# A change to a kernel

A Trainium2 kernel in raw Bass. Each change is traced through the code before it is run; then its result is given, and at the end why.

## The inputs

From the reference program:

~~~python
kernel_name = 'mk_conv_preact_d1_conv_nchw256_ec19a6'
_drawn_inputs = setup_inputs
def setup_inputs(seed: int = 0):
    np.random.seed(seed)
    _w = jnp.asarray
    def _rec_inputs():
        import jax
        import jax.numpy as jnp
        _gk = jax.random.key(seed)
        x = -0.0002422 + 1 * jax.random.normal(jax.random.fold_in(_gk, 1), (16, 256, 80, 80), jnp.float32)
        return x
    x = _rec_inputs()
    def _L0_conv_setup():
        import jax, jax.numpy as jnp
        import numpy as np
        NUM_HEADS = 8
        key = jax.random.key(seed)
        ks = jax.random.split(key, 6)
        B, C, H, W = (16, 256, 80, 80)
        N = H * W
        x = jax.random.normal(ks[0], (B, C, H, W), dtype=jnp.float32)
        qkv_w = jax.random.normal(ks[1], (3 * C, C), dtype=jnp.float32) * C ** (-0.5)
        qkv_b = jax.random.normal(ks[2], (3 * C,), dtype=jnp.float32) * 0.02
        pos_enc = jax.random.normal(ks[3], (1, N, C), dtype=jnp.float32) * 0.02
        proj_w = jax.random.normal(ks[4], (C, C), dtype=jnp.float32) * C ** (-0.5)
        proj_b = jax.random.normal(ks[5], (C,), dtype=jnp.float32) * 0.02
        return {'x': x, 'qkv_w': qkv_w, 'qkv_b': qkv_b, 'pos_enc': pos_enc, 'proj_w': proj_w, 'proj_b': proj_b}
    _L0_conv_all = _L0_conv_setup()
    _L0_conv_in = {k: v for k, v in _L0_conv_all.items() if k in ('qkv_w', 'qkv_b', 'pos_enc', 'proj_w', 'proj_b', )}
    del _L0_conv_all
    return {
        "x": x,
        "L0_conv_qkv_w": _L0_conv_in["qkv_w"],
        "L0_conv_qkv_b": _L0_conv_in["qkv_b"],
        "L0_conv_pos_enc": _L0_conv_in["pos_enc"],
        "L0_conv_proj_w": _L0_conv_in["proj_w"],
        "L0_conv_proj_b": _L0_conv_in["proj_b"],
    }
def setup_inputs(seed=0):
    import zlib
    import numpy as np
    out = dict(_drawn_inputs(seed))
    spreads = {}
    factors = {'L0_conv_pos_enc': 8.0, 'L0_conv_proj_b': 2.705}
    for name, (base, spread) in spreads.items():
        noise = np.random.default_rng([zlib.crc32(name.encode()), seed]).standard_normal(out[name].shape)
        drawn = base * np.exp(spread * noise) if base else spread * noise
        out[name] = jnp.asarray(drawn.astype(out[name].dtype))
    for name, factor in factors.items():
        out[name] = (out[name] * factor).astype(out[name].dtype)
    return out
~~~

## The kernel

This version passes the check below. Parts that the changes do not touch are left out, as marked.

~~~python
from contextlib import ExitStack
import numpy as np
import concourse.bass as bass
from concourse import mybir
B, C, H, W = 16, 256, 80, 80
N = H * W
HEADS = 8
HD = C // HEADS
P = 128
CC = C // P
GROUP = C // 32
BLK = 512
HALF = BLK // 2
TILES = HALF // P
HEAD = N % BLK
NBLK = 1 + N // BLK
NHB = N // HALF
HPC = P // HD
SLOTS = 22
EARLY = SLOTS - NBLK
GRP0 = 7
WIN = 4 * (GRP0 - 1)
STATS_AT = (5, 6, 7, 8)
INVERT_AT = (3, 4)
PRIME, PRIME_DMA = 3, 16
GN_EPS = 1e-5
Z_EPS = 1e-6
def build(nc, x, wqk_d, wv_d, pw_d, bq_d, bk_d, bv_d, pb_d, pos, ident_d, gavg_d, hmask_d, bmask_d, esel_d, posb_d, y):
    F32 = mybir.dt.float32
    F32R = mybir.dt.float32r
    ALU = mybir.AluOpType
    ACT = mybir.ActivationFunctionType
    ctx = ExitStack()
    with ctx:
        def sb(name, shape, dt=F32):
            return ctx.enter_context(nc.sbuf_tensor(name, shape, dt))
        def ps(name, shape):
            return ctx.enter_context(nc.psum_tensor(name, shape, F32))
        def sem(name):
            return ctx.enter_context(nc.semaphore(name))
        ring = sb("ring", [P, SLOTS, CC, BLK])
# ... lines 42 to 47 left out
        posb = sb("posb", [P, 2, TILES * C])
        kacc = sb("kacc", [P, TILES, C])
        wqk = sb("wqk", [P, 2, CC, 2 * C], F32R)
        wv = sb("wv", [P, CC, C])
# ... lines 52 to 75 left out
        gvar = sb("gvar", [P, CC])
        gtmp = sb("gtmp", [P, CC])
        rstd = sb("rstd", [P, CC])
        psG = ps("psG", [P, CC, BLK])
        psT = ps("psT", [P, 2, BLK])
        psK = ps("psK", [P, 2, BLK])
        psQ = ps("psQ", [P, 2, BLK])
        w_loaded = sem("w_loaded")
        x_first = [sem(f"x_first{i}") for i in range(4)]
        pos_raw = [sem(f"pos_raw{i}") for i in range(2)]
        pos_added = sem("pos_added")
        pos_stored = [sem(f"pos_stored{i}") for i in range(2)]
        x_loaded = sem("x_loaded")
        pos_loaded = sem("pos_loaded")
        stored = sem("stored")
        w_high = sem("w_high")
        bvm_ready = sem("bvm_ready")
        bpb_done = sem("bpb_done")
        setup_done = sem("setup_done")
        stats_done = sem("stats_done")
        gn_step = sem("gn_step")
# ... lines 97 to 107 left out
        xtl_ready = sem("xtl_ready")
        kt_ready = sem("kt_ready")
        kr_ready = sem("kr_ready")
        kh_ready = sem("kh_ready")
# ... lines 112 to 130 left out
        zb_done = sem("zb_done")
        u_ready = sem("u_ready")
        uh_ready = sem("uh_ready")
        ul_ready = sem("ul_ready")
        o_done = sem("o_done")
        out_ready = sem("out_ready")
        wqk_raw = q[:, 0, 0:CC * 2 * C].rearrange("p (c n) -> p c n", c=CC)
        esel_raw = q[:, 0, 2048:2048 + GRP0 * CC * P].rearrange("p (j n) -> p j n", n=P)
        bvm = q[:, 1, 0:CC * P].rearrange("p (c n) -> p c n", c=CC)
        bk_b = ring[:, SLOTS - 1, 0, :]
        PIECES, PH = 5, NHB // 5
        piece = [ring[:, NBLK + 3 * i:NBLK + 3 * i + 3, :, :].rearrange("p s c n -> p (s c n)")[:, 0:PH * HALF * CC]
                 for i in range(2)]
        def start(t):
            return HEAD + (t - 1) * BLK
        def slot(b, t):
            return (NBLK * b + t) % SLOTS
        def cols(t, n):
            return bass.ds(0 if n == HEAD else start(t), n)
        block = ctx.enter_context(nc.Block())
        primed = [xtl_ready, kt_ready, out_ready, t_done, xh_ready, xl_ready, kacc_done, kl_ready, g_done, o_done]
        primed_dma = [x_loaded, stored]
        @block.sync
        def _(sp):
            smalls = [(wqk_raw, wqk_d.rearrange("c p n -> p c n")), (esel_raw, esel_d), (wv[:], wv_d.rearrange("c p n -> p c n")),
                      (pw[:], pw_d.rearrange("c p n -> p c n")), (ident[:], ident_d), (gavg[:], gavg_d),
                      (bmask[:], bmask_d), (hmask[:], hmask_d), (bq[:], bq_d), (bv[:], bv_d), (pb[:], pb_d)]
            def load_piece(k):
                if k >= 2:
                    sp.wait_ge(pos_stored[k % 2], 16 * (k // 2))
                src = pos[k * PH * HALF:(k + 1) * PH * HALF, :].rearrange("(g p) n -> p g n", p=P)
                sp.dma_start(piece[k % 2].rearrange("p (g n) -> p g n", n=C), src).then_inc(pos_raw[k % 2], 16)
            def store_piece(k):
                sp.wait_ge(pos_added, k + 1)
                dst = posb_d[k * PH:(k + 1) * PH].rearrange("h p n -> p h n")
                sp.dma_start(dst, piece[k % 2].rearrange("p (h n) -> p h n", n=TILES * C)).then_inc(pos_stored[k % 2], 16)
            for i in range(TILES):
                sp.dma_start(bk_b[:, i * C:(i + 1) * C], bk_d.partition_broadcast(P)).then_inc(w_loaded, 16)
            load_piece(0)
            load_piece(1)
            for dst, src in smalls:
                sp.dma_start(dst, src).then_inc(w_loaded, 16)
            def load_x(b, t, n):
                return sp.dma_start(ring[:, slot(b, t), :, 0:n],
                                    x[b, :, :, cols(t, n)].rearrange("c p n -> p c n"))
            for t in range(NBLK):
                if t >= 4:
                    sp.wait_ge(x_first[t % 4], 16 * (t // 4))
                load_x(0, t, HEAD if t == 0 else BLK).then_inc(x_first[t % 4], 16)
                if t % 3 == 2 and t < 12:
                    store_piece(t // 3)
                    if t // 3 + 2 < PIECES:
                        load_piece(t // 3 + 2)
            store_piece(PIECES - 1)
            sp.wait_ge(pos_stored[0], 16 * 3)
            sp.wait_ge(pos_stored[1], 16 * 2)
            def load_pos_at(b, h, parity):
                sp.wait_ge(kt_ready, PRIME + NHB * b + h - 1)
                sp.wait_ge(pos_loaded, (16 * NHB) * b + 16 * h)
                sp.dma_start(posb[:, parity, :], posb_d[h, :, :]).then_inc(pos_loaded, 16)
            def load_next_x(b, t, n):
                sp.wait_ge(x_loaded, PRIME_DMA + 16 * (NBLK * b + t))
                load_x(b + 1, t, n).then_inc(x_loaded, 16)
            def store_y(b, t, n):
                sp.wait_ge(out_ready, PRIME + CC * (NBLK * b + t + 1))
                sp.wait_ge(stored, PRIME_DMA + (16 * NBLK) * b + 16 * t)
                sp.dma_start(y[b, :, :, cols(t, n)].rearrange("c p n -> p c n"),
                             ring[:, slot(b, t), :, 0:n]).then_inc(stored, 16)
            def batch(b, last):
                def pos_pair(i):
                    load_pos_at(b, 2 * i + 2, 0)
                    load_pos_at(b, 2 * i + 3, 1)
                with sp.Fori(0, NBLK - 1 - EARLY) as i:
                    pos_pair(i)
                if not last:
                    sp.wait_ge(stored, PRIME_DMA + 16 * NBLK * b)
                    load_next_x(b, 0, HEAD)
                with sp.Fori(0, EARLY - 1) as i:
                    load_pos_at(b, 2 * i + NHB - 1 - 2 * (EARLY - 1), 0)
                    load_pos_at(b, 2 * i + NHB - 2 * (EARLY - 1), 1)
                    if not last:
                        load_next_x(b, i + 1, BLK)
                load_pos_at(b, NHB - 1, 0)
                store_y(b, 0, HEAD)
                with sp.Fori(0, (NBLK - EARLY) // 2) as i:
                    for s in (1, 2):
                        store_y(b, 2 * i + s, BLK)
                        if not last:
                            load_next_x(b, 2 * i + s + EARLY - 1, BLK)
                if not last:
                    sp.wait_ge(ml_ready, b + 1)
                    for h in range(2):
                        sp.wait_ge(pos_loaded, 16 * (NHB * (b + 1) + h))
                        sp.dma_start(posb[:, h, :], posb_d[h, :, :]).then_inc(pos_loaded, 16)
                with sp.Fori((NBLK - EARLY) // 2, 6) as i:
                    for s in (1, 2):
                        store_y(b, 2 * i + s, BLK)
            for h in range(2):
                sp.dma_start(posb[:, h, :], posb_d[h, :, :]).then_inc(pos_loaded, 16)
                sp.wait_ge(pos_loaded, 16 * (h + 1))
            with sp.Fori(0, B - 1) as b:
                batch(b, False)
            batch(B - 1, True)
            sp.wait_ge(stored, PRIME_DMA + 16 * NBLK * B)
        @block.tensor
        def _(pe):
            mm = nc.tensor.matmul
            def gn_group_mean(b):
                pe.wait_ge(gn_step, 10 * b + 1)
                mm(psT[:, 0, 0:CC], gavg[:], mv[:, :, 0], start=True, stop=True).then_inc(gn_mean, 1)
            def gn_group_var(b):
                pe.wait_ge(gn_step, 10 * b + 4)
                mm(psT[:, 0, 0:CC], gavg[:], gvar[:], start=True, stop=True).then_inc(gn_var, 1)
            pe.wait_ge(bvm_ready, 1)
            for c in range(CC):
                last = mm(psK[:, 0, c * C:(c + 1) * C], bvm[:, c, :], pw[:, c, :], start=True, stop=True)
            last.then_inc(bpb_done, 1)
            gn_group_mean(0)
            gn_group_var(0)
            pe.wait_ge(setup_done, 1)
            def transpose_and_k(b, h, par, hp, tok):
                n = NHB * b + h
                pe.wait_ge(xh_ready, PRIME + n + 1)
                pe.wait_ge(xl_ready, PRIME + n + 1)
                if not (isinstance(h, int) and h == 0):
                    pe.wait_ge(xtl_ready, PRIME + n - 1)
                for i in range(TILES):
                    for c in range(CC):
                        last = nc.tensor.transpose(psT[:, hp, i * C + c * P:i * C + (c + 1) * P],
                                                   xn[:, hp, c, i * P:(i + 1) * P], ident[:])
                last.then_inc(t_done, 1)
                if isinstance(h, int) and h == 0:
                    pe.wait_ge(out_ready, PRIME + CC * (NBLK * b - 1))
                else:
                    pe.wait_ge(kt_ready, PRIME + n - 1)
                for i in range(TILES):
                    s = tok + i * P
                    terms = [(c, a, w) for c in range(CC) for a, w in ((0, 0), (0, 1), (1, 0))]
# ... lines 269 to 271 left out
                last.then_inc(k_done, 1)
            def gram(b, h, hp, stop=False):
                n = NHB * b + h
                pe.wait_ge(xtl_ready, PRIME + n + 1)
                pe.wait_ge(kl_ready, PRIME + n + 1)
                for i in range(TILES):
                    for c in range(CC):
                        mm(psG[:, c, :], xt[:, hp, 0, i, c * P:(c + 1) * P], kk[:, hp, i, :, :],
                           start=False, stop=False)
                        last = mm(psG[:, c, C:2 * C], xt[:, hp, 1, i, c * P:(c + 1) * P], kk[:, hp, i, 0, :],
                                  start=False, stop=stop and i == TILES - 1)
                last.then_inc(g_done, 1)
            def query(b, t, par, n, m):
                if n == HEAD:
                    pe.wait_ge(out_ready, PRIME + CC * NBLK * b)
                else:
                    pe.wait_ge(q_saved, CC * (NBLK * b + t) + m - 1)
                terms = [(c, a, w) for c in range(CC) for w, a in ((0, 0), (0, 1), (1, 0))]
                for j, (c, a, w) in enumerate(terms):
                    last = mm(psQ[:, m, 0:n], wqk[:, w, c, m * P:(m + 1) * P], hl[:, par, a, c, 0:n],
                              start=(j == 0), stop=(j == len(terms) - 1))
                last.then_inc(q_done, 1)
            def denominators(g, lo, hi):
                blocks = list(range(GRP0)) if g == 0 else list(range(GRP0, NBLK))
                for t in blocks[lo:hi]:
                    for half in range(TILES if t else 1):
                        s = (start(t) if t else 0) + half * HALF
                        for c in range(CC):
                            w = WIN + 64 - 4 * (t - blocks[0]) - 64 * half
                            last = mm(psT[:, g, 0:HALF], swin[:, c, w:w + P], q[:, c, s:s + HALF],
                                      start=(t == blocks[0] and half == 0 and c == 0),
                                      stop=(t == blocks[-1] and half == 1 and c == CC - 1))
                if hi == len(blocks):
                    last.then_inc(den_done, 1)
            def spread_z(b, t):
                n = BLK if t else HEAD
                g = 0 if t < GRP0 else 1
                if t in (0, GRP0):
                    pe.wait_ge(zl_ready, 2 * b + g + 1)
                if t:
                    pe.wait_ge(u_ready, NBLK * b + t)
                for c in range(CC):
                    last = mm(psG[:, c, 0:n], esel[:, (t - g * GRP0) * CC + c, :], zhl[:, g, 0:n],
                              start=True, stop=True)
                last.then_inc(zb_done, 1)
            def output(b, t):
# ... lines 318 to 327 left out
                for m in range(CC):
# ... lines 329 to 331 left out
                    last.then_inc(o_done, 1)
            def batch(b, last_batch):
                transpose_and_k(b, 0, 1, 0, 0)
                for c in range(CC):
# ... lines 336 to 338 left out
                def step(t, par):
                    transpose_and_k(b, 2 * t - 1, par, 1, 0)
                    gram(b, 2 * t - 2, 0)
                    pe.wait_ge(xl_ready, PRIME + NHB * b + 2 * t + 1)
                    query(b, t, par, BLK, 0)
                    transpose_and_k(b, 2 * t, par, 0, HALF)
                    gram(b, 2 * t - 1, 1)
                    query(b, t, par, BLK, 1)
# ... lines 347 to 356 left out
                query(b, t, 1, BLK, 1)
                pe.wait_ge(kacc_done, PRIME + NHB * (b + 1))
                for c in range(CC):
                    for i in range(TILES):
# ... lines 361 to 399 left out
        def _(dve):
            v = nc.vector
            def x_stats(b, t, n):
                for c in range(CC):
                    last = v.bn_stats(stats[:, c, t, :], ring[:, slot(b, t), c, 0:n])
                last.then_inc(stats_done, 1)
            def gn_channels(b):
                dve.wait_ge(stats_done, NBLK * (b + 1))
                v.tensor_copy(landing[:], stats[:, 0, 0, 0:2])
                for c in range(CC):
                    last = v.bn_aggr(mv[:, c, :], stats[:, c, :, :].rearrange("p t s -> p (t s)"))
                last.then_inc(gn_step, 1)
            def gn_offsets(b):
                dve.wait_ge(gn_mean, b + 1)
                dve.wait_ge(gn_step, 10 * b + 1)
                v.tensor_copy(gmean[:], psT[:, 0, 0:CC])
                v.tensor_tensor(gdev[:], mv[:, :, 0], psT[:, 0, 0:CC], ALU.subtract).then_inc(gn_step, 1)
                dve.wait_ge(gn_step, 10 * b + 2)
                v.tensor_tensor(gtmp[:], gdev[:], gdev[:], ALU.mult).then_inc(gn_step, 1)
                dve.wait_ge(gn_step, 10 * b + 3)
                v.tensor_tensor(gvar[:], gtmp[:], mv[:, :, 1], ALU.add).then_inc(gn_step, 1)
            def gn_rstd(b):
                dve.wait_ge(gn_var, b + 1)
                v.tensor_scalar(gvar[:], psT[:, 0, 0:CC], GN_EPS, None, ALU.add).then_inc(gn_step, 1)
                dve.wait_ge(gn_sqrt, b + 1)
                v.reciprocal(rstd[:], gtmp[:]).then_inc(gn_step, 1)
                dve.wait_ge(gn_step, 10 * b + 6)
                v.tensor_tensor(gdev[:], rstd[:], rstd[:], ALU.mult).then_inc(gn_step, 1)
                dve.wait_ge(gn_step, 10 * b + 7)
                v.tensor_tensor(gdev[:], gdev[:], gvar[:], ALU.mult).then_inc(gn_step, 1)
                dve.wait_ge(gn_step, 10 * b + 8)
                v.tensor_scalar(gdev[:], gdev[:], -0.5, 1.5, ALU.mult, ALU.add).then_inc(gn_step, 1)
                dve.wait_ge(gn_step, 10 * b + 9)
                v.tensor_tensor(rstd[:], rstd[:], gdev[:], ALU.mult).then_inc(gn_step, 1)
                dve.wait_ge(gn_step, 10 * b + 10)
            def normalise(b, t, h, hp, tok):
                n = NHB * b + h
                if isinstance(h, int) and h == 0:
                    if not (isinstance(b, int) and b == 0):
                        dve.wait_ge(t_done, PRIME + n)
                        dve.wait_ge(xh_ready, PRIME + n)
                        dve.wait_ge(xl_ready, PRIME + n)
                else:
                    dve.wait_ge(t_done, PRIME + n - 1)
                    dve.wait_ge(xh_ready, PRIME + n - 1)
                    dve.wait_ge(xl_ready, PRIME + n - 1)
                for c in range(CC):
                    last = v.tensor_scalar(xn[:, hp, c, :], ring[:, slot(b, t), c, tok:tok + HALF],
                                           gmean[:, c:c + 1], rstd[:, c:c + 1], ALU.subtract, ALU.mult)
                last.then_inc(xn_ready, 1)
            def key_rest(b, h, hp, between=lambda: None):
                n = NHB * b + h
                dve.wait_ge(k_done, n + 1)
                dve.wait_ge(pos_loaded, 16 * (n + 1))
                dve.wait_ge(kacc_done, PRIME + n)
                dve.wait_ge(kl_ready, PRIME + n)
                v.tensor_tensor(kt[:], psK[:, hp, :], posb[:, hp, :], ALU.add).then_inc(kt_ready, 1)
                dve.wait_ge(xth_ready, n + 1)
                v.tensor_tensor(xt[:, hp, 1, :, :].rearrange("p i n -> p (i n)"), psT[:, hp, :],
                                xt[:, hp, 0, :, :].rearrange("p i n -> p (i n)"), ALU.subtract).then_inc(xtl_ready, 1)
                between()
                dve.wait_ge(kh_ready, n + 1)
                v.tensor_tensor(kk[:, hp, :, 1, :], kt[:].rearrange("p (i n) -> p i n", i=TILES), kk[:, hp, :, 0, :],
                                ALU.subtract).then_inc(kl_ready, 1)
            def invert(b, g, lo, hi):
                dve.wait_ge(zt_step, 7 * b + 3 * g + 1)
                v.reciprocal(kt[:, lo:hi], kt[:, lo:hi]).then_inc(zt_step, 1)
            def z_low(b, g):
                dve.wait_ge(zh_ready, 2 * b + g + 1)
                v.tensor_tensor(zhl[64:128, g, :], kt[0:64, :], zhl[0:64, g, :], ALU.subtract).then_inc(zl_ready, 1)
            def scale_q(b, t, n):
                dve.wait_ge(zb_done, NBLK * b + t + 1)
                v.tensor_tensor(q[:, :, cols(t, n)], q[:, :, cols(t, n)], psG[:, :, 0:n], ALU.mult).then_inc(u_ready, 1)
            def residual(b, t, n, psO):
                for m in range(CC):
                    dve.wait_ge(o_done, PRIME + CC * (NBLK * b + t) + m + 1)
                    xs = ring[:, slot(b, t), m, 0:n]
                    v.scalar_tensor_tensor(out=xs, in0=psO[:, m, 0:n], scalar=pb[:, m:m + 1], in1=xs,
                                           op0=ALU.add, op1=ALU.add).then_inc(out_ready, 1)
            v.memset(ones[:], 1.0)
            v.memset(zeps[:], Z_EPS)
            v.memset(kacc[:], 0.0).then_inc(kacc_zero, 1)
            v.memset(swin[:], 0.0)
            v.memset(zeros[:].bitcast(F32), 0.0)
            dve.wait_ge(w_loaded, 16 * 13)
            for c in range(CC):
                last = v.tensor_scalar(bvm[:, c, :], bmask[:], bv[:, c:c + 1], None, ALU.mult)
            last.then_inc(bvm_ready, 1)
            v.tensor_copy(esel[:], esel_raw)
            v.tensor_copy(wqk[:, 0, :, :], wqk_raw).then_inc(w_high, 1)
            dve.wait_ge(w_high, 1)
            v.tensor_tensor(wqk[:, 1, :, :], wqk_raw, wqk[:, 0, :, :], ALU.subtract)
            dve.wait_ge(bpb_done, 1)
            v.tensor_copy(bpb[:].rearrange("p c n -> p (c n)"), psK[:, 0, :]).then_inc(setup_done, 1)
            for k in range(PIECES):
                dve.wait_ge(pos_raw[k % 2], 16 * (k // 2 + 1))
                for h in range(PH):
                    seg = piece[k % 2][:, h * TILES * C:(h + 1) * TILES * C]
                    last = v.tensor_tensor(seg, seg, bk_b, ALU.add)
                last.then_inc(pos_added, 1)
            for t in range(NBLK):
                dve.wait_ge(x_first[t % 4], 16 * (t // 4 + 1))
                x_stats(0, t, BLK if t else HEAD)
            gn_channels(0)
            gn_offsets(0)
            gn_rstd(0)
            normalise(0, 0, 0, 0, 0)
            def batch(b, last_batch):
                def pair(t, with_stats):
                    key_rest(b, 2 * t - 2, 0, lambda: normalise(b, t, 2 * t, 0, HALF))
                    if isinstance(t, int) and t == NBLK - 1:
                        key_rest(b, 2 * t - 1, 1)
                    else:
                        key_rest(b, 2 * t - 1, 1, lambda: normalise(b, t + 1, 2 * t + 1, 1, 0))
                    if with_stats:
                        dve.wait_ge(x_loaded, PRIME_DMA + 16 * (NBLK * b + t - NBLK + EARLY + 1))
                        x_stats(b + 1, t - NBLK + EARLY, BLK)
                normalise(b, 1, 1, 1, 0)
                with dve.Fori(0, 2) as i:
                    pair(2 * i + 1, False)
                    pair(2 * i + 2, False)
                if not last_batch:
                    dve.wait_ge(x_loaded, PRIME_DMA + 16 * (NBLK * b + 1))
                    x_stats(b + 1, 0, HEAD)
                with dve.Fori(2, 5) as i:
                    pair(2 * i + 1, not last_batch)
                    pair(2 * i + 2, not last_batch)
                pair(NBLK - 2, not last_batch)
                pair(NBLK - 1, not last_batch)
                key_rest(b, NHB - 1, 0)
                dve.wait_ge(ksum_done, b + 1)
                v.tensor_copy(ksc[:], psK[:, 0, 0:CC]).then_inc(ksc_ready, 1)
                dve.wait_ge(ksc_ready, b + 1)
                for c in range(CC):
                    s = WIN + 64 + 32 * c
                    last = v.tensor_scalar(swin[:, c, s:s + HPC], hmask[:], ksc[:, c:c + 1], None, ALU.mult)
                last.then_inc(swin_ready, 1)
                v.memset(kacc[:], 0.0).then_inc(kacc_zero, 1)
                gt = posb[:, 0, :].rearrange("p (c n) -> p c n", c=CC)
                dve.wait_ge(gl_copied, b + 1)
                v.tensor_tensor(gt, psG[:, :, 0:C], gt, ALU.add).then_inc(gt_ready, 1)
                dve.wait_ge(kv_done, b + 1)
                for c in range(CC):
                    last = v.tensor_tensor(posb[:, 1, c * P:(c + 1) * P], psK[:, 1, c * P:(c + 1) * P], bmask[:], ALU.mult)
                last.then_inc(kvm_ready, 1)
                dve.wait_ge(m_done, b + 1)
                for c in range(CC):
                    last = v.scalar_tensor_tensor(out=posb[:, 0, c * C:(c + 1) * C], in0=bpb[:, c, :], scalar=ksc[:, c:c + 1],
                                                  in1=psQ[:, 0, c * C:(c + 1) * C], op0=ALU.mult, op1=ALU.add)
                last.then_inc(m_sum, 1)
                dve.wait_ge(mh_ready, b + 1)
                v.tensor_tensor(mhl[:, 1, :, :].rearrange("p c n -> p (c n)"), posb[:, 0, :],
                                mhl[:, 0, :, :].rearrange("p c n -> p (c n)"), ALU.subtract).then_inc(ml_ready, 1)
                invert(b, 0, 0, HALF)
                z_low(b, 0)
                scale_q(b, 0, HEAD)
                scale_q(b, 1, BLK)
                for t in range(2, NBLK):
                    scale_q(b, t, BLK)
                    residual(b, t - 2, BLK if t > 2 else HEAD, psK if t % 2 else psQ)
                    if t in INVERT_AT:
                        k = INVERT_AT.index(t)
                        invert(b, 1, k * HALF // 2, (k + 1) * HALF // 2)
                    if t == INVERT_AT[-1] + 1:
                        z_low(b, 1)
                    if not last_batch:
                        if t in STATS_AT:
                            k = EARLY + STATS_AT.index(t)
                            dve.wait_ge(x_loaded, PRIME_DMA + 16 * (NBLK * b + k + 1))
                            x_stats(b + 1, k, BLK)
                        if t == 9:
                            gn_channels(b + 1)
                        if t == 10:
                            gn_offsets(b + 1)
                        if t == 11:
                            gn_rstd(b + 1)
                        if t == 12:
                            normalise(b + 1, 0, 0, 0, 0)
                residual(b, NBLK - 2, BLK, psK)
                residual(b, NBLK - 1, BLK, psQ)
            with dve.Fori(0, B - 1) as b:
                batch(b, False)
            batch(B - 1, True)
        @block.scalar
        def _(act):
            a = nc.scalar.activation
            def gn_root(b):
                act.wait_ge(gn_step, 10 * b + 5)
                a(gtmp[:], gvar[:], ACT.Sqrt).then_inc(gn_sqrt, 1)
            def xn_high(b, h, par, hp, tok, free):
                act.wait_ge(xn_ready, NHB * b + h + 1)
                free(act)
                a(hl[:, par, 0, :, tok:tok + HALF], xn[:, hp, :, :], ACT.Copy).then_inc(xh_ready, 1)
            def rest(b, h, hp):
                n = NHB * b + h
                act.wait_ge(t_done, PRIME + n + 1)
                if isinstance(h, int) and h == 0:
                    act.wait_ge(g_done, PRIME + n)
                else:
                    act.wait_ge(g_done, PRIME + n - 1)
                a(xt[:, hp, 0, :, :].rearrange("p i n -> p (i n)"), psT[:, hp, :], ACT.Copy).then_inc(xth_ready, 1)
                act.wait_ge(kt_ready, PRIME + n + 1)
                a(kt[:], kt[:], ACT.Relu).then_inc(kr_ready, 1)
                act.wait_ge(kr_ready, n + 1)
                a(kk[:, hp, :, 0, :], kt[:].rearrange("p (i n) -> p i n", i=TILES), ACT.Copy).then_inc(kh_ready, 1)
            def save_q(b, t, n, m):
                act.wait_ge(q_done, CC * (NBLK * b + t) + m + 1)
                a(q[:, m, cols(t, n)], psQ[:, m, 0:n], ACT.Relu, bias=bq[:, m:m + 1]).then_inc(q_saved, 1)
            def block_free(b, t):
                return lambda eng: eng.wait_ge(q_done, CC * (NBLK * b + t - 1))
            def phase_free(b, k):
                return lambda eng: eng.wait_ge(o_done, PRIME + CC * (NBLK * b + k))
            def z_eps(b, g):
                act.wait_ge(den_done, 2 * b + g + 1)
                if g:
                    act.wait_ge(zl_ready, 2 * b + 1)
                a(kt[:, 0:HALF], psT[:, g, 0:HALF], ACT.Identity, bias=zeps[:, 0:1]).then_inc(zt_step, 1)
            def z_high(b, g):
                done = 7 * b + (6 if g else 2)
                act.wait_ge(zt_step, done)
                a(kt[0:64, HALF:BLK], kt[64:128, 0:HALF], ACT.Copy).then_inc(zt_step, 1)
                act.wait_ge(zt_step, done + 1)
                a(zhl[0:64, g, :], kt[0:64, :], ACT.Copy).then_inc(zh_ready, 1)
            def u_high(b, t, n, buf):
                act.wait_ge(u_ready, NBLK * b + t + 1)
                if not (isinstance(t, int) and t < 3):
                    act.wait_ge(o_done, PRIME + CC * (NBLK * b + t - 2))
                a(ubuf[buf][:, 0, :, 0:n], q[:, :, cols(t, n)], ACT.Copy).then_inc(uh_ready, 1)
            gn_root(0)
            xn_high(0, 0, 1, 0, 0, lambda eng: None)
            def batch(b, last_batch):
                xn_high(b, 1, 0, 1, 0, phase_free(b, 0))
                rest(b, 0, 0)
                save_q(b, 0, HEAD, 0)
                save_q(b, 0, HEAD, 1)
                def step(t, par):
                    xn_high(b, 2 * t, par, 0, HALF, lambda eng: None)
                    rest(b, 2 * t - 1, 1)
                    save_q(b, t, BLK, 0)
                    xn_high(b, 2 * t + 1, 1 - par, 1, 0, block_free(b, t + 1))
                    rest(b, 2 * t, 0)
                    save_q(b, t, BLK, 1)
                with act.Fori(0, 5) as i:
                    step(2 * i + 1, 0)
                    step(2 * i + 2, 1)
                step(NBLK - 2, 0)
                xn_high(b, NHB - 1, 1, 0, HALF, lambda eng: None)
                rest(b, NHB - 2, 1)
                rest(b, NHB - 1, 0)
                save_q(b, NBLK - 1, BLK, 0)
                save_q(b, NBLK - 1, BLK, 1)
                act.wait_ge(g_done, PRIME + NHB * (b + 1))
                act.wait_ge(kt_ready, PRIME + NHB * (b + 1))
                a(posb[:, 0, :].rearrange("p (c n) -> p c n", c=CC), psG[:, :, C:2 * C], ACT.Copy).then_inc(gl_copied, 1)
                act.wait_ge(m_sum, b + 1)
                a(mhl[:, 0, :, :].rearrange("p c n -> p (c n)"), posb[:, 0, :], ACT.Copy).then_inc(mh_ready, 1)
                z_eps(b, 0)
                z_high(b, 0)
                u_high(b, 0, HEAD, 0)
                z_eps(b, 1)
                for t in (1, 2, 3, 4):
                    u_high(b, t, BLK, t % 3)
                z_high(b, 1)
                u_high(b, 5, BLK, 2)
                u_high(b, 6, BLK, 0)
                for t in (7, 8, 9, 10):
                    u_high(b, t, BLK, t % 3)
                if not last_batch:
                    gn_root(b + 1)
                u_high(b, 11, BLK, 2)
                u_high(b, 12, BLK, 0)
                if not last_batch:
                    xn_high(b + 1, 0, 1, 0, 0, phase_free(b, NBLK - 2))
            with act.Fori(0, B - 1) as b:
                batch(b, False)
            batch(B - 1, True)
        @block.gpsimd
        def _(pool):
            g = nc.gpsimd
            def xn_low(b, h, par, hp, tok):
                pool.wait_ge(xh_ready, PRIME + NHB * b + h + 1)
                g.tensor_tensor(hl[:, par, 1, :, tok:tok + HALF], xn[:, hp, :, :], hl[:, par, 0, :, tok:tok + HALF],
                                ALU.subtract).then_inc(xl_ready, 1)
            def key_sum(b, h):
                n = NHB * b + h
                pool.wait_ge(kr_ready, n + 1)
                pool.wait_ge(kacc_zero, b + 1)
                pool.wait_ge(kacc_done, PRIME + n)
                g.tensor_tensor(kacc[:].rearrange("p i n -> p (i n)"), kacc[:].rearrange("p i n -> p (i n)"), kt[:],
                                ALU.add).then_inc(kacc_done, 1)
            def u_low(b, t, n, buf):
                pool.wait_ge(uh_ready, NBLK * b + t + 1)
                g.tensor_tensor(ubuf[buf][:, 1, :, 0:n], q[:, :, cols(t, n)], ubuf[buf][:, 0, :, 0:n],
                                ALU.subtract).then_inc(ul_ready, 1)
            for s in primed:
                pool.sem_inc(s, PRIME)
            for s in primed_dma:
                pool.sem_inc(s, PRIME_DMA)
            xn_low(0, 0, 1, 0, 0)
            def batch(b, last_batch):
                with pool.Fori(0, 6) as i:
                    for s in (1, 2):
                        t = 2 * i + s
                        par = (s + 1) % 2
                        xn_low(b, 2 * t - 1, par, 1, 0)
                        key_sum(b, 2 * t - 2)
                        xn_low(b, 2 * t, par, 0, HALF)
                        key_sum(b, 2 * t - 1)
                key_sum(b, NHB - 1)
                u_low(b, 0, HEAD, 0)
                with pool.Fori(0, 4) as i:
                    for s in (1, 2, 3):
                        u_low(b, 3 * i + s, BLK, s % 3)
                if not last_batch:
                    xn_low(b + 1, 0, 1, 0, 0)
            with pool.Fori(0, B - 1) as b:
                batch(b, False)
            batch(B - 1, True)
def kernel(**inputs):
    import concourse.bacc as bacc
    from concourse.bass_utils import run_bass_kernel_spmd
    x = np.ascontiguousarray(inputs["x"])
    qkv_w = np.asarray(inputs["L0_conv_qkv_w"])
    qkv_b = np.asarray(inputs["L0_conv_qkv_b"])
    proj_w = np.asarray(inputs["L0_conv_proj_w"])
    proj_b = np.asarray(inputs["L0_conv_proj_b"])
    chan = np.arange(P)
    same_head = (chan[:, None] // HD == chan[None, :] // HD)
    row = 32 * np.arange(CC)[None, :, None] + 4 * np.arange(GRP0)[:, None, None] + (chan // HD)[None, None, :]
    esel = (np.arange(P)[:, None, None, None] % 64 == row[None]).reshape(P, GRP0 * CC, P)
    arrays = {
        "x": x.reshape(B, CC, P, N),
        "wqk": np.ascontiguousarray(qkv_w[:2 * C].T).reshape(CC, P, 2 * C),
        "wv": np.ascontiguousarray(qkv_w[2 * C:].T).reshape(CC, P, C),
        "pw": np.ascontiguousarray(proj_w.T).reshape(CC, P, C),
        "bq": np.ascontiguousarray(qkv_b[:C].reshape(CC, P).T),
        "bk": np.ascontiguousarray(qkv_b[C:2 * C].reshape(1, C)),
        "bv": np.ascontiguousarray(qkv_b[2 * C:].reshape(CC, P).T),
        "pb": np.ascontiguousarray(proj_b.reshape(CC, P).T),
        "pos": np.ascontiguousarray(np.asarray(inputs["L0_conv_pos_enc"]).reshape(N, C)),
        "ident": np.eye(P, dtype=np.float32),
        "gavg": (chan[:, None] // GROUP == chan[None, :] // GROUP).astype(np.float32) / GROUP,
        "hmask": (chan[:, None] // HD == np.arange(HPC)[None, :]).astype(np.float32),
        "bmask": same_head.astype(np.float32),
        "esel": esel.astype(np.float32),
    }
    arrays = {f"in_{name}": a for name, a in arrays.items()}
    nc = bacc.Bacc("TRN2", target_bir_lowering=False, num_devices=1)
    f32 = mybir.dt.float32
    args = [nc.dram_tensor(name, a.shape, f32, kind="ExternalInput").ap() for name, a in arrays.items()]
    posb = nc.dram_tensor("pos_plus_bk", (NHB, P, TILES * C), f32, kind="Internal").ap()
    y = nc.dram_tensor("y", (B, CC, P, N), f32, kind="ExternalOutput").ap()
    build(nc, *args, posb, y)
    r = run_bass_kernel_spmd(nc, [arrays], core_ids=[0])
    return r.results[0]["y"].reshape(B, C, H, W)
~~~

## The check

Each version is built for the chip and then run in the instruction-level simulator with its race detector on. The run must end, and the outputs must be finite and agree with the reference within bounds. A version can fail by a data race, a semaphore race, a deadlock, NaN or inf, wrong values, a read of memory that it has not written, or a refusal by the build. The simulator fills memory that was never written with NaN and refuses most reads of bytes that still belong to an earlier tile.

## Change 1, to the kernel above

~~~diff
--- before.py
+++ after.py
@@ -82,9 +82,8 @@
         psQ = ps("psQ", [P, 2, BLK])
         w_loaded = sem("w_loaded")
         x_first = [sem(f"x_first{i}") for i in range(4)]
-        pos_raw = [sem(f"pos_raw{i}") for i in range(2)]
         pos_added = sem("pos_added")
-        pos_stored = [sem(f"pos_stored{i}") for i in range(2)]
+        pos_stored = sem("pos_stored")
         x_loaded = sem("x_loaded")
         pos_loaded = sem("pos_loaded")
         stored = sem("stored")
@@ -137,10 +136,7 @@
         wqk_raw = q[:, 0, 0:CC * 2 * C].rearrange("p (c n) -> p c n", c=CC)
         esel_raw = q[:, 0, 2048:2048 + GRP0 * CC * P].rearrange("p (j n) -> p j n", n=P)
         bvm = q[:, 1, 0:CC * P].rearrange("p (c n) -> p c n", c=CC)
-        bk_b = ring[:, SLOTS - 1, 0, :]
-        PIECES, PH = 5, NHB // 5
-        piece = [ring[:, NBLK + 3 * i:NBLK + 3 * i + 3, :, :].rearrange("p s c n -> p (s c n)")[:, 0:PH * HALF * CC]
-                 for i in range(2)]
+        bk_b = ring[:, 0, :, HEAD:BLK]
         def start(t):
             return HEAD + (t - 1) * BLK
         def slot(b, t):
@@ -155,21 +151,6 @@
             smalls = [(wqk_raw, wqk_d.rearrange("c p n -> p c n")), (esel_raw, esel_d), (wv[:], wv_d.rearrange("c p n -> p c n")),
                       (pw[:], pw_d.rearrange("c p n -> p c n")), (ident[:], ident_d), (gavg[:], gavg_d),
                       (bmask[:], bmask_d), (hmask[:], hmask_d), (bq[:], bq_d), (bv[:], bv_d), (pb[:], pb_d)]
-            def load_piece(k):
-                if k >= 2:
-                    sp.wait_ge(pos_stored[k % 2], 16 * (k // 2))
-                src = pos[k * PH * HALF:(k + 1) * PH * HALF, :].rearrange("(g p) n -> p g n", p=P)
-                sp.dma_start(piece[k % 2].rearrange("p (g n) -> p g n", n=C), src).then_inc(pos_raw[k % 2], 16)
-            def store_piece(k):
-                sp.wait_ge(pos_added, k + 1)
-                dst = posb_d[k * PH:(k + 1) * PH].rearrange("h p n -> p h n")
-                sp.dma_start(dst, piece[k % 2].rearrange("p (h n) -> p h n", n=TILES * C)).then_inc(pos_stored[k % 2], 16)
-            for i in range(TILES):
-                sp.dma_start(bk_b[:, i * C:(i + 1) * C], bk_d.partition_broadcast(P)).then_inc(w_loaded, 16)
-            load_piece(0)
-            load_piece(1)
-            for dst, src in smalls:
-                sp.dma_start(dst, src).then_inc(w_loaded, 16)
             def load_x(b, t, n):
                 return sp.dma_start(ring[:, slot(b, t), :, 0:n],
                                     x[b, :, :, cols(t, n)].rearrange("c p n -> p c n"))
@@ -177,13 +158,23 @@
                 if t >= 4:
                     sp.wait_ge(x_first[t % 4], 16 * (t // 4))
                 load_x(0, t, HEAD if t == 0 else BLK).then_inc(x_first[t % 4], 16)
-                if t % 3 == 2 and t < 12:
-                    store_piece(t // 3)
-                    if t // 3 + 2 < PIECES:
-                        load_piece(t // 3 + 2)
-            store_piece(PIECES - 1)
-            sp.wait_ge(pos_stored[0], 16 * 3)
-            sp.wait_ge(pos_stored[1], 16 * 2)
+                if t == 3:
+                    for dst, src in smalls:
+                        sp.dma_start(dst, src).then_inc(w_loaded, 16)
+                    for i in range(TILES):
+                        sp.dma_start(bk_b[:, i, :], bk_d.partition_broadcast(P)).then_inc(w_loaded, 16)
+            def load_raw_pos(h):
+                if h >= 2:
+                    sp.wait_ge(kt_ready, PRIME + h - 1)
+                    sp.wait_ge(pos_stored, 16 * (h - 1))
+                if h:
+                    sp.wait_ge(pos_loaded, 16 * h)
+                sp.dma_start(posb[:, h % 2, :], pos[h, :, :]).then_inc(pos_loaded, 16)
+            def store_pos(h):
+                sp.wait_ge(pos_added, h + 1)
+                if h:
+                    sp.wait_ge(pos_stored, 16 * h)
+                sp.dma_start(posb_d[h, :, :], posb[:, h % 2, :]).then_inc(pos_stored, 16)
             def load_pos_at(b, h, parity):
                 sp.wait_ge(kt_ready, PRIME + NHB * b + h - 1)
                 sp.wait_ge(pos_loaded, (16 * NHB) * b + 16 * h)
@@ -196,12 +187,18 @@
                 sp.wait_ge(stored, PRIME_DMA + (16 * NBLK) * b + 16 * t)
                 sp.dma_start(y[b, :, :, cols(t, n)].rearrange("c p n -> p c n"),
                              ring[:, slot(b, t), :, 0:n]).then_inc(stored, 16)
-            def batch(b, last):
-                def pos_pair(i):
+            def first_phase_a():
+                for h in range(NHB):
+                    store_pos(h)
+                    if h + 2 < NHB:
+                        load_raw_pos(h + 2)
+                    early = h - (NHB - 2 * EARLY - 2)
+                    if early >= 0 and early % 2 == 0:
+                        load_next_x(0, early // 2, BLK if early else HEAD)
+            def phase_a(b, last):
+                with sp.Fori(0, NBLK - 1 - EARLY) as i:
                     load_pos_at(b, 2 * i + 2, 0)
                     load_pos_at(b, 2 * i + 3, 1)
-                with sp.Fori(0, NBLK - 1 - EARLY) as i:
-                    pos_pair(i)
                 if not last:
                     sp.wait_ge(stored, PRIME_DMA + 16 * NBLK * b)
                     load_next_x(b, 0, HEAD)
@@ -211,6 +208,7 @@
                     if not last:
                         load_next_x(b, i + 1, BLK)
                 load_pos_at(b, NHB - 1, 0)
+            def phase_b(b, last):
                 store_y(b, 0, HEAD)
                 with sp.Fori(0, (NBLK - EARLY) // 2) as i:
                     for s in (1, 2):
@@ -225,12 +223,16 @@
                 with sp.Fori((NBLK - EARLY) // 2, 6) as i:
                     for s in (1, 2):
                         store_y(b, 2 * i + s, BLK)
-            for h in range(2):
-                sp.dma_start(posb[:, h, :], posb_d[h, :, :]).then_inc(pos_loaded, 16)
-                sp.wait_ge(pos_loaded, 16 * (h + 1))
-            with sp.Fori(0, B - 1) as b:
-                batch(b, False)
-            batch(B - 1, True)
+            load_raw_pos(0)
+            load_raw_pos(1)
+            first_phase_a()
+            sp.wait_ge(pos_stored, 16 * NHB)
+            phase_b(0, False)
+            with sp.Fori(1, B - 1) as b:
+                phase_a(b, False)
+                phase_b(b, False)
+            phase_a(B - 1, True)
+            phase_b(B - 1, True)
             sp.wait_ge(stored, PRIME_DMA + 16 * NBLK * B)
         @block.tensor
         def _(pe):
@@ -449,8 +451,12 @@
                 last.then_inc(xn_ready, 1)
             def key_rest(b, h, hp, between=lambda: None):
                 n = NHB * b + h
+                dve.wait_ge(pos_loaded, 16 * (n + 1))
+                if isinstance(b, int) and b == 0:
+                    both = posb[:, hp, :].rearrange("p (i n) -> p i n", i=TILES)
+                    v.tensor_tensor(both, both, bk_b, ALU.add).then_inc(pos_added, 1)
+                    dve.wait_ge(pos_added, h + 1)
                 dve.wait_ge(k_done, n + 1)
-                dve.wait_ge(pos_loaded, 16 * (n + 1))
                 dve.wait_ge(kacc_done, PRIME + n)
                 dve.wait_ge(kl_ready, PRIME + n)
                 v.tensor_tensor(kt[:], psK[:, hp, :], posb[:, hp, :], ALU.add).then_inc(kt_ready, 1)
@@ -481,6 +487,9 @@
             v.memset(kacc[:], 0.0).then_inc(kacc_zero, 1)
             v.memset(swin[:], 0.0)
             v.memset(zeros[:].bitcast(F32), 0.0)
+            for t in range(4):
+                dve.wait_ge(x_first[t % 4], 16)
+                x_stats(0, t, BLK if t else HEAD)
             dve.wait_ge(w_loaded, 16 * 13)
             for c in range(CC):
                 last = v.tensor_scalar(bvm[:, c, :], bmask[:], bv[:, c:c + 1], None, ALU.mult)
@@ -489,17 +498,11 @@
             v.tensor_copy(wqk[:, 0, :, :], wqk_raw).then_inc(w_high, 1)
             dve.wait_ge(w_high, 1)
             v.tensor_tensor(wqk[:, 1, :, :], wqk_raw, wqk[:, 0, :, :], ALU.subtract)
+            for t in range(4, NBLK):
+                dve.wait_ge(x_first[t % 4], 16 * (t // 4 + 1))
+                x_stats(0, t, BLK)
             dve.wait_ge(bpb_done, 1)
             v.tensor_copy(bpb[:].rearrange("p c n -> p (c n)"), psK[:, 0, :]).then_inc(setup_done, 1)
-            for k in range(PIECES):
-                dve.wait_ge(pos_raw[k % 2], 16 * (k // 2 + 1))
-                for h in range(PH):
-                    seg = piece[k % 2][:, h * TILES * C:(h + 1) * TILES * C]
-                    last = v.tensor_tensor(seg, seg, bk_b, ALU.add)
-                last.then_inc(pos_added, 1)
-            for t in range(NBLK):
-                dve.wait_ge(x_first[t % 4], 16 * (t // 4 + 1))
-                x_stats(0, t, BLK if t else HEAD)
             gn_channels(0)
             gn_offsets(0)
             gn_rstd(0)
@@ -515,17 +518,24 @@
                         dve.wait_ge(x_loaded, PRIME_DMA + 16 * (NBLK * b + t - NBLK + EARLY + 1))
                         x_stats(b + 1, t - NBLK + EARLY, BLK)
                 normalise(b, 1, 1, 1, 0)
-                with dve.Fori(0, 2) as i:
-                    pair(2 * i + 1, False)
-                    pair(2 * i + 2, False)
-                if not last_batch:
-                    dve.wait_ge(x_loaded, PRIME_DMA + 16 * (NBLK * b + 1))
-                    x_stats(b + 1, 0, HEAD)
-                with dve.Fori(2, 5) as i:
-                    pair(2 * i + 1, not last_batch)
-                    pair(2 * i + 2, not last_batch)
-                pair(NBLK - 2, not last_batch)
-                pair(NBLK - 1, not last_batch)
+                if isinstance(b, int) and b == 0:
+                    for t in range(1, NBLK):
+                        pair(t, t > NBLK - EARLY)
+                        if t == NBLK - EARLY:
+                            dve.wait_ge(x_loaded, PRIME_DMA + 16)
+                            x_stats(1, 0, HEAD)
+                else:
+                    with dve.Fori(0, 2) as i:
+                        pair(2 * i + 1, False)
+                        pair(2 * i + 2, False)
+                    if not last_batch:
+                        dve.wait_ge(x_loaded, PRIME_DMA + 16 * (NBLK * b + 1))
+                        x_stats(b + 1, 0, HEAD)
+                    with dve.Fori(2, 5) as i:
+                        pair(2 * i + 1, not last_batch)
+                        pair(2 * i + 2, not last_batch)
+                    pair(NBLK - 2, not last_batch)
+                    pair(NBLK - 1, not last_batch)
                 key_rest(b, NHB - 1, 0)
                 dve.wait_ge(ksum_done, b + 1)
                 v.tensor_copy(ksc[:], psK[:, 0, 0:CC]).then_inc(ksc_ready, 1)
@@ -577,7 +587,8 @@
                             normalise(b + 1, 0, 0, 0, 0)
                 residual(b, NBLK - 2, BLK, psK)
                 residual(b, NBLK - 1, BLK, psQ)
-            with dve.Fori(0, B - 1) as b:
+            batch(0, False)
+            with dve.Fori(1, B - 1) as b:
                 batch(b, False)
             batch(B - 1, True)
         @block.scalar
@@ -736,7 +747,8 @@
         "bk": np.ascontiguousarray(qkv_b[C:2 * C].reshape(1, C)),
         "bv": np.ascontiguousarray(qkv_b[2 * C:].reshape(CC, P).T),
         "pb": np.ascontiguousarray(proj_b.reshape(CC, P).T),
-        "pos": np.ascontiguousarray(np.asarray(inputs["L0_conv_pos_enc"]).reshape(N, C)),
+        "pos": np.ascontiguousarray(
+            np.asarray(inputs["L0_conv_pos_enc"]).reshape(NHB, TILES, P, C).transpose(0, 2, 1, 3)).reshape(NHB, P, TILES * C),
         "ident": np.eye(P, dtype=np.float32),
         "gavg": (chan[:, None] // GROUP == chan[None, :] // GROUP).astype(np.float32) / GROUP,
         "hmask": (chan[:, None] // HD == np.arange(HPC)[None, :]).astype(np.float32),
~~~

### Trace

1. Diff in order.
- Semaphores: `pos_raw` is removed and `pos_stored` becomes one semaphore.
- `bk_b` moves to `ring[:, 0, :, HEAD:BLK]`; the `piece` buffers go.
- SP setup: the piece traffic goes. Small loads follow x block 3, then two `bk_b` loads; `load_raw_pos` and `store_pos` are new.
- SP batches: `first_phase_a` replaces the first half of batch 0; `phase_a` and `phase_b` split the rest.
- DVE: `key_rest` adds `bk_b` into `posb` in batch 0. Stats are reordered, the piece adds go, and batch 0 is unrolled outside the loop.
- Host: `pos` becomes `(NHB, P, TILES*C)`.

2. Constants: N = 6400, HEAD = 6400 % 512 = 256, NBLK = 13, NHB = 25, EARLY = 22 - 13 = 9, CC = TILES = 2. `slot(b, t) = (13b + t) % 22`.

3. Does the new `bk_b` collide with the first x load? It is [P, 2, 256] in slot 0, columns 256..511. `load_x(0, 0, HEAD)` writes columns 0..255 of slot 0, and blocks 1..12 write slots 1..12. These are disjoint. The add uses `both` and `bk_b`, both [P, 2, 256] fp32 in SBUF, which is legal on VectorE. Both start at partition 0.

4. Are the `bk_b` bytes written before they are read? There are 11 smalls plus 2 `bk_b` loads, 13 in all, and `dve.wait_ge(w_loaded, 16 * 13)` needs every increment. This closes. The early `x_stats` calls for t = 0..3 wait on `x_first[t]` at 16; t = 4 waits on `x_first[0]` at 32. SP waits for 16 before the second increment, so no mixing occurs.

5. Does the position protocol deadlock? Before the loop SP issues raw loads 0 and 1, the second after `pos_loaded` 16. DVE at h = 0 needs `pos_loaded` 16, adds, raises `pos_added` to 1 and then waits for it. `store_pos(0)` follows; `load_raw_pos(2)` needs `kt_ready` 3+1 = 4, `pos_stored` 16 and `pos_loaded` 32. The `kt_ready` wait covers the last DVE read of parity 0 and the `pos_stored` wait covers the DMA read. At h = 12, `load_raw_pos(14)` needs `kt_ready` 16 (keys 0..12 done) and `pos_stored` 208 (13 stores). At h = 22, `load_raw_pos(24)` needs `kt_ready` 26, `pos_stored` 368 and `pos_loaded` 384. All are reachable, and each DMA increment is ordered by a full wait on the preceding one. The host layout puts row `h*256 + i*128 + p` at [h, p, i*C + c], which matches the k tiles.

6. Do the DVE stats waits in batch 0 match the early loads? After pair 4 DVE waits `x_loaded` 32. The load of next block 0 is issued at h = 5, whose add is in pair 3. Pair 5 waits 48, for the load issued at h = 7. Pair 12 waits 16+16*9 = 160, for block 8, issued at h = 21. No cycle.

7. How many early x loads does `first_phase_a` issue? `early = h - (NHB - 2 * EARLY - 2)` = h - 5. The even nonnegative values occur at h = 5, 7, ..., 21, 23, so `early // 2` is 0, 1, ..., 8, 9. That is ten loads. The general `phase_a` issues block 0 and then `Fori(0, EARLY - 1)` gives blocks 1..8, nine in all. Nothing caps the last trip: h = 23 lies within `range(25)`.

8. Where does the tenth land? `load_next_x(0, 9, BLK)` writes `ring[:, slot(1, 9), :, 0:512]`, and (13 + 9) % 22 = 0. Slot 0 holds batch 0's x block 0 in columns 0..255 and `bk_b` in columns 256..511. Both are still needed.

9. Is some wait holding this DMA back? Before it SP has `store_pos(23)`, which waits `pos_added` 24, the add for h = 23. `load_raw_pos(25)` is skipped because h + 2 = 25. `load_next_x` waits `x_loaded` 16 + 16*9 = 160, meaning the nine earlier loads landed. None of these waits for the add of h = 24 or for batch 0's residual.

10. The readers: `key_rest(b, NHB - 1, 0)` adds `bk_b` for h = 24 after `pos_loaded` 400, which comes from the raw load issued at SP's h = 22 trip, before the tenth x load. That wait cannot order the reader against the tenth load. `residual(b, 0, ...)` reads and writes slot 0, m = 0 and 1, columns 0..255, at t = 2 of the output loop. The first DVE wait for `x_loaded` 176 is at t = 5, after it. `store_y(0, 0)` also reads slot 0, behind SP's wait for `pos_stored` 400 and with no wait for `x_loaded` 176. So the write into slot 0 is unordered against the DVE read of `bk_b` and the in-place residual.

11. Aftermath: `phase_b` loads block 9 again in its proper place, so `x_loaded` runs 16 ahead for the rest of the kernel. Waits such as `PRIME_DMA + 16 * (NBLK * b + k + 1)` are then met one load early. That adds further unordered reads rather than a hang, as every count is only higher.

12. Does the final position store still have its source? `store_pos(24)` reads `posb[:, 0, :]` after `pos_added` 25. ACT writes `posb[:, 0, :]` by the `gl_copied` copy after waits on `g_done` and `kt_ready` only. The `pos_stored` 400 wait is on SP, and no printed DVE or ACT wait depends on it before that write. A second unordered pair therefore exists: DMA read against ACT write. DVE's masked write to `posb[:, 1, ...]` has the same shape against `store_pos(23)`, though much later. The omitted PE lines could add waits, but the step 10 pairs rest on printed SP and DVE waits.

13. Later reads of `posb_d` are issued after `sp.wait_ge(pos_stored, 16 * NHB)`, which closes DRAM ordering. The legal later overwrite of slot 0 follows `store_y(0, 1)`, whose `stored` 32 wait covers store 0.

14. Ranking: the tenth load, at h = 23, is issued on every schedule and writes live slot 0 bytes with nothing ordering it against the h = 24 add or the residual. The `posb` reuse race comes next, and wrong x and bias values would follow. The forecast is a data race on ring slot 0.

Verdict before the run: it fails with a data race (chance of passing: 3 in 100).

### Result

The version failed with a data race.

~~~text
RaceCondition: Single-core race (core 0)
READ(ring) without proper synchronization with prior op WRITE(ring) that updates x_loaded to 176, but this READ only waited on x_loaded >= 160. The prior op is SDMA packets on HWDGE queue of SP (qSPDynamicHW) engines 0,1,2,3,4,5,6,7,8,9,10,11,12,13,14,15 (#84 on engine 0).
Prior Instruction I-272 :  SP DMACopy wait:S[x_loaded]>=160 out=[dt.float32@ring_set:[[22528, 128], [512, 2], [1, 512]]] in=[dt.float32@in_x_set+1642752:[[6400, 128], [819200, 2], [1, 512]]] queue=qSPDynamicHW mode=Copy oob_is_err=True cce_op=AluOpType.bypass single_packet=False ant_dge_precooked=True  update:S[x_loaded]+=16
Current Instruction I-3148 : DVE TensorTensor wait:S[pos_loaded]>=400 out=[dt.float32@posb_set:[[1024, 128], [1, 512]]] in=[dt.float32@posb_set:[[1024, 128], [1, 512]], dt.float32@ring_set+256:[[22528, 128], [512, 2], [1, 256]]] op=AluOpType.add  update:S[pos_added]++1
~~~

## Trying a fix

Steps 7 to 10 found it: I-272 is the tenth load, raising `x_loaded` to 176 in slot 0; I-3148 is the h = 24 `bk_b` add, covered only to 160. Cap it at `EARLY`; order step 12's `posb` overwrite after `pos_stored` 400 too.

~~~diff
--- before.py
+++ after.py
@@ -194,5 +194,5 @@
                         load_raw_pos(h + 2)
                     early = h - (NHB - 2 * EARLY - 2)
-                    if early >= 0 and early % 2 == 0:
+                    if 0 <= early < 2 * EARLY and early % 2 == 0:
                         load_next_x(0, early // 2, BLK if early else HEAD)
             def phase_a(b, last):
@@ -662,4 +662,5 @@
                 act.wait_ge(g_done, PRIME + NHB * (b + 1))
                 act.wait_ge(kt_ready, PRIME + NHB * (b + 1))
+                act.wait_ge(pos_stored, 16 * NHB)
                 a(posb[:, 0, :].rearrange("p (c n) -> p c n", c=CC), psG[:, :, C:2 * C], ACT.Copy).then_inc(gl_copied, 1)
                 act.wait_ge(m_sum, b + 1)
~~~

Early loads become blocks 0 to 8, ending at `x_loaded` 160; `phase_b` alone issues block 9, after slot 0 is stored. The ACT wait for 400 closes `store_pos(24)` before the `gl_copied` write, and DVE's later `posb` writes follow. SP reaches 25 stores without needing `gl_copied`, so no cycle appears. `pos_stored` stays at 400 for later batches. The left-out PE lines and the unrolled batch 0 remain small risks. Chance of passing: 90 in 100.

The patched version passed the check.

The pass confirms that both lines together leave no race the check reports and no deadlock; the patched version was not run on a chip. The cap cures the fault and keeps the nine intended early loads. The ACT wait was not tested alone; it gives up the overlap of the `gl_copied` copy with the last position store. Moving the early load under `if h + 2 < NHB` would drop h = 23 as well.

## Why change 1 failed

A reader must be ordered after the write, as by a wait for its increment, or the write must be ordered after the read; the message states the first half. Before the change, the early part of each batch stopped at block 8 through `Fori(0, EARLY - 1)`, and `bk_b` lay in slot 21.

A chip could be harmed: by the code nothing keeps the DMA, issued at h = 23, from replacing x block 0 before its residual or the bias before the add for h = 24 (not run).

The trace in hindsight. The forecast of a data race on ring slot 0 was right. Steps 7 to 10 decided it.

The first run stopped before it could show step 12's pair or step 11's early-met waits. The patched version closes step 12's pair: `act.wait_ge(pos_stored, 16 * NHB)` orders ACT's write of `posb[:, 0, :]` after the last store, and `gl_copied` carries that order to DVE's write of `posb[:, 1, ...]`. Step 12 noted that omitted PE lines might add waits. No run tested the cap without that wait, so the check never showed whether it would report the pair.

To carry over. When a hardware-style loop with a fixed trip count is unrolled into a condition on another index, count the trips at both ends and compute the ring slot of the last load. Check who still reads that slot, including constants parked in its unused columns.
